# A change to a kernel

A Trainium2 kernel in raw Bass. Each change is traced through the code before it is run; then its result is given, and at the end why.

## The inputs

The reference program's inputs, by name, type and shape:

~~~text
x: float32 [8, 128, 512]
ctx_4096: float32 [8, 128, 512]
mask_BxSxS2_bk0: bool [8, 128, 128]
L0_attn_q_codes: int32 [512, 4096]
L0_attn_q_scales: float32 [4, 4096]
L0_attn_k_codes: int32 [512, 1024]
L0_attn_k_scales: float32 [4, 1024]
L0_attn_v_codes: int32 [512, 1024]
L0_attn_v_scales: float32 [4, 1024]
L0_attn_o_codes: int32 [4096, 512]
L0_attn_o_scales: float32 [32, 512]
L0_xattn_position_bias: float32 [32, 128, 128]
L0_xattn_ln_weight: float32 [512]
L0_xattn_w_q: float32 [4096, 512]
L0_xattn_w_k: float32 [4096, 512]
L0_xattn_w_v: float32 [4096, 512]
L0_xattn_w_out: float32 [512, 4096]
L0_ffn_gate_w: float32 [8, 512]
L0_ffn_lora_A: float32 [8, 64, 512]
L0_ffn_lora_B: float32 [8, 512, 64]
L1_attn_Wq: float32 [512, 512]
L1_attn_Wk: float32 [512, 128]
L1_attn_Wv: float32 [512, 128]
L1_attn_Wo: float32 [512, 512]
L1_xattn_Wq: float32 [512, 4096]
L1_xattn_bq: float32 [4096]
L1_xattn_Wkv: float32 [512, 2048]
L1_xattn_bkv: float32 [2048]
L1_xattn_Wo: float32 [4096, 512]
L1_xattn_bo: float32 [512]
L1_ffn_weight: float32 [512, 512]
L1_ffn_bias: float32 [512]
L1_ffn_lora_A: float32 [3, 16, 512]
L1_ffn_lora_B: float32 [3, 512, 16]
L1_ffn_lora_start_indices: int32 [4]
~~~

## The kernel

This version passes the check below. Parts that the changes do not touch are left out, as marked.

~~~python
from contextlib import ExitStack
import numpy as np
import concourse.bass as bass
from concourse import mybir
F32 = mybir.dt.float32
F32R = mybir.dt.float32r
I32 = mybir.dt.int32
U8 = mybir.dt.uint8
ALU = mybir.AluOpType
ACT = mybir.ActivationFunctionType
AX = mybir.AxisListType
B = 8
S = 128
D = 512
KT = D // 128
NH = 32
HD = 128
HALF = 4
TOK = HALF * S
EPS = 1e-5
MASKED = -1e30
HI, LO = 0, 1
def matmul3(pe, out, stationary, moving, first, last):
    pe.matmul(out, stationary(HI), moving(HI), start=first, stop=False, skip_group_check=True)
    pe.matmul(out, stationary(HI), moving(LO), start=False, stop=False, skip_group_check=True)
    return pe.matmul(out, stationary(LO), moving(HI), start=False, stop=last, skip_group_check=True)
def wait_count(eng, sem, count):
    if isinstance(count, int) and count <= 0:
        return
    eng.wait_ge(sem, count)
# ... lines 31 to 42 left out
class Norm:
    def __init__(self, ctx, sems, nc, name, x, xT, scratch, banks, ident, rms_weight=None, rms_loaded=None):
        self.nc, self.x, self.xT, self.scratch, self.banks, self.ident = nc, x, xT, scratch, banks, ident
        self.rms_weight, self.rms_loaded = rms_weight, rms_loaded
        self.factors = 1 if rms_weight is None else 2
        def small(n, shape):
            return ctx.enter_context(nc.sbuf_tensor(f"{name}_{n}", shape, F32))
        def sem(n):
            return sems.new(f"{name}_{n}")
# ... lines 52 to 69 left out
        self.ready = sem("xt_ready")
    def statistics(self, dve, x_ready=None):
        for h in range(2):
# ... lines 73 to 83 left out
            dve.tensor_scalar(var_eps, var, EPS, None, ALU.add).then_inc(self.var_ready, 1)
# ... lines 85 to 88 left out
    def vector(self, dve):
        if self.rms_weight is not None:
            dve.wait_ge(self.rms_loaded, 16)
        for b in range(B + 1):
            if b < B:
                if b % HALF == 0:
                    dve.wait_ge(self.factor_ready, b // HALF + 1)
# ... lines 96 to 102 left out
    def vector_low(self, dve, b):
# ... lines 104 to 106 left out
        if self.rms_weight is None:
            dve.tensor_tensor(self.xT[:, LO, :, tokens], bank, as_f32(self.xT[:, HI, :, tokens]), ALU.subtract)\
               .then_inc(self.ready, 1)
        else:
# ... lines 111 to 114 left out
            last.then_inc(self.ready, 1)
    def update_x(self, dve):
        rstd = self.factor[:, 0, :]
        dve.tensor_scalar(self.one_plus[:], rstd, 1.0, None, ALU.add)
        dve.tensor_tensor(self.mean_rstd[:], self.mean_var[:, :, 0], rstd, ALU.mult).then_inc(self.update_ready, 1)
# ... lines 120 to 133 left out
    def tensor(self, pe, batches=range(B)):
        for b in batches:
            pe.wait_ge(self.normed, b + 1)
            if b >= 2:
                pe.wait_ge(self.ready, b - 1)
            for k in range(KT):
                last = pe.transpose(self.banks[:, b % 2, k * 128:(k + 1) * 128],
                                    self.scratch[:, b % 2, k * 128:(k + 1) * 128], self.ident[:])
            last.then_inc(self.transposed, 1)
    def scalar(self, act, batches=range(B)):
        if self.rms_weight is not None and batches[0] == 0:
            act.wait_ge(self.rms_loaded, 16)
        for b in batches:
            act.wait_ge(self.transposed, b + 1)
            bank = self.banks[:, b % 2, :].rearrange("p (k t) -> p k t", k=KT)
            tokens = slice(b * S, (b + 1) * S)
            if self.rms_weight is None:
                act.activation(self.xT[:, HI, :, tokens], bank, ACT.Copy).then_inc(self.hi_ready, 1)
            else:
                for k in range(KT):
                    last = act.activation(self.xT[:, HI, k, tokens], bank[:, k, :], ACT.Copy,
                                          scale=self.rms_weight[:, k:k + 1])
                last.then_inc(self.hi_ready, 1)
# ... lines 157 to 208 left out
def attention(nc, sems, name, plan, x, ident, weights, source, rope=None, causal=None, pad_mask=None,
# ... lines 210 to 212 left out
    H, NK, BU, UG, UH = P.heads, P.kv_heads, P.unit_batches, P.group_units, P.half_units
    biases = out_bias
    masked = causal is not None or pad_mask is not None
    with ExitStack() as ctx:
        def sb(n, shape, dt=F32):
            return ctx.enter_context(nc.sbuf_tensor(f"{name}_{n}", shape, dt))
        def pb(n, shape):
            return ctx.enter_context(nc.psum_tensor(f"{name}_{n}", shape, F32))
        def sem(n):
            return sems.new(f"{name}_{n}")
# ... lines 223 to 226 left out
        w_q = sb("w_q", [128, 2, H, D], F32R)
        w_k = sb("w_k", [128, 2, NK, D], F32R)
# ... lines 229 to 252 left out
        norm = Norm(ctx, sems, nc, f"{name}_norm", x, xT, scratch, out_bank, ident, rms_cols, rms_loaded)
# ... lines 254 to 256 left out
        projected = sem("projected")
# ... lines 258 to 272 left out
        attended = sem("attended")
# ... lines 274 to 278 left out
        const_loaded = sem("const_loaded")
# ... lines 280 to 284 left out
        if rope is not None:
            cosine, sine = sb("cosine", [128, S]), sb("sine", [128, S])
            direct = sb("direct", [128, 2, TOK])
            crossed = sb("crossed", [128, 2, TOK])
            rotated, qk_ready = sem("rotated"), sem("qk_ready")
        if causal is not None:
            causal_add = sb("causal_add", [128, S])
# ... lines 292 to 334 left out
        def tasks_at(g, j, fixed):
            ahead, places = P.target(j)
            half = 2 * g + ahead
# ... lines 338 to 345 left out
        def turns_at(g, j, fixed):
            half = 2 * g + j // UH + 1
# ... lines 348 to 356 left out
        def _(sp):
            def load(kind, i, number, slot, of):
# ... lines 359 to 361 left out
                width = weights[kind].shape[2]
# ... lines 363 to 376 left out
            if source is not None:
                for n in range(2 * KT):
                    if n >= RING:
                        sp.wait_ge(context_ready, n - RING + 1)
                    sp.dma_start(context_piece(n)[0], source[n // KT, n % KT]).then_inc(context_loaded[n], 16)
                if pad_mask is None:
                    sp.wait_ge(context_ready, 2 * KT)
            if rope is not None:
                sp.dma_start(cosine[:], rope[0]).then_inc(const_loaded, 16)
                sp.dma_start(sine[:], rope[1]).then_inc(const_loaded, 16)
            if causal is not None:
                sp.dma_start(causal_add[:], causal).then_inc(const_loaded, 16)
            if pad_mask is not None:
                sp.dma_start(mask_bytes[:], pad_mask).then_inc(const_loaded, 16)
# ... lines 391 to 406 left out
        def _(pe):
            norm.tensor(pe, range(HALF))
            def step(g, j, fixed, odd):
# ... lines 410 to 415 left out
                if unit_there(s + 1, fixed):
                    j1 = (j + 1) % UG
                    g1 = g + (j + 1) // UG
                    if j1 % UH == 0:
                        half = 2 * g1 + P.half_of(j1)
                        if rope is not None:
                            wait_count(pe, qk_ready, P.qk_per_half * (half + 1))
                        else:
                            wait_count(pe, task_read, P.PER_HALF * half + P.qk_per_half)
# ... lines 425 to 446 left out
                if unit_there(s, fixed):
# ... lines 448 to 460 left out
                    last.then_inc(attended, 1)
                for kind, i, k, half, number, slot in turns_at(g, j, fixed):
                    wait_count(pe, v_copied, P.kv_heads * half + i + 1)
# ... lines 464 to 466 left out
                    last.then_inc(projected, 1)
                for kind, i, k, half, number, slot in tasks_at(g, j, fixed):
# ... lines 469 to 473 left out
                    if fixed and half < 2:
                        if k == 0:
                            pe.wait_ge(norm.ready, HALF * (half + 1))
                        if source is not None and k == 1:
                            pe.wait_ge(context_ready, KT * (half + 1))
# ... lines 479 to 482 left out
                    last.then_inc(v_projected if kind == "v" else projected, 1)
# ... lines 484 to 491 left out
        def _(act):
            def split_high(args, cycle, odd):
# ... lines 494 to 496 left out
                else:
                    wait_count(act, projected, last_task_use(kind, i, of))
# ... lines 499 to 502 left out
                raw = as_f32(staged[:, slot, 0:D]) if codes else staged[:, slot, 0:D]
# ... lines 504 to 506 left out
                act.activation(weight(kind, i, HI, odd), raw, ACT.Copy).then_inc(chunk_hi, 1)
# ... lines 508 to 511 left out
            def split_context(h):
                for n in range(h * KT, (h + 1) * KT):
                    raw, (k, tokens) = context_piece(n)
                    act.wait_ge(context_loaded[n], 16)
                    act.activation(kvT[:, HI, k, tokens], raw, ACT.Copy).then_inc(context_hi, 1)
# ... lines 517 to 522 left out
            def tasks_high(g, j, fixed):
                for kind, i, k, half, number, slot in tasks_at(g, j, fixed):
                    bank = proj_bank[:, P.bank_of(k), :]
                    if kind in "qk":
                        out = (qT if kind == "q" else kT)[:, HI, slot, i, :]
                        if rope is not None:
                            act.wait_ge(rotated, P.qk_per_half * half + qk_place(k) + 1)
# ... lines 530 to 532 left out
                        act.wait_ge(projected, number + 1)
                        done = task_hi
                    else:
                        out, done = vT[i], v_copied
                        act.wait_ge(v_projected, P.kv_heads * half + i + 1)
                        if context_late and fixed and half == 0:
                            act.wait_ge(context_ready, 2 * KT)
                    if biases is not None:
                        act.activation(out, bank, ACT.Identity, bias=columns[kind][:, i:i + 1]).then_inc(done, 1)
                    else:
                        act.activation(out, bank, ACT.Copy).then_inc(done, 1)
            def step(g, j, fixed, odd):
                s = g * UG + j
                if unit_there(s, fixed):
                    act.wait_ge(probs_transposed, s + 1)
                    act.activation(probsT[:, HI, :], probsT_bank[:], ACT.Copy).then_inc(probsT_hi, 1)
# ... lines 549 to 557 left out
                for kind, i, k, half, number, slot in turns_at(g, j, fixed):
                    act.wait_ge(projected, number + 1)
                    act.activation(v_part(HI, slot, i), v_bank(k), ACT.Copy).then_inc(task_hi, 1)
                if unit_there(s, fixed):
                    act.wait_ge(attended, s + 1)
                    wait_count(act, out_done, s * BU)
                    act.activation(outT[:, HI, :], outT_bank[:], ACT.Copy).then_inc(outT_hi, 1)
# ... lines 565 to 571 left out
        def _(dve):
            def dequantize(chunks, cycle):
                for kind, i, number, slot, of in chunks:
                    dve.wait_ge(chunk_loaded[slot], chunk_load_count(kind, i, cycle))
                    dve.scalar_tensor_tensor(as_f32(staged[:, slot, :]), staged[:, slot, :], 8.0, scales[:, slot, :],
                                              ALU.subtract, ALU.mult).then_inc(dequantized, 1)
# ... lines 578 to 586 left out
            wait_count(dve, const_loaded, 16 * n_consts)
            def step(g, j, fixed, odd):
# ... lines 589 to 593 left out
                if unit_there(s + 1, fixed):
# ... lines 595 to 605 left out
                    if pad_mask is not None:
# ... lines 607 to 609 left out
                        dve.tensor_tensor(out.rearrange("p (b h) k -> p b h k", b=BU),
                                          scores.rearrange("p (b h) k -> p b h k", b=BU),
                                          head_bias[:].unsqueeze(1).broadcast_to(b4), ALU.add).then_inc(biased, 1)
                        wait_count(dve, biased, 2 * s + 3)
                        o4 = out.rearrange("p (b h) k -> p b h k", b=BU)
                        dve.tensor_tensor(o4, o4, pad_add[:, batch:batch + BU, :].unsqueeze(2).broadcast_to(b4),
                                          ALU.add).then_inc(biased, 1)
# ... lines 617 to 619 left out
                    if scale != 1.0:
                        dve.wait_ge(row_max, s + 2)
                        dve.tensor_scalar(exp_bias[:], neg_max[:], scale, None, ALU.mult).then_inc(bias_ready, 1)
                if unit_there(s - 1, fixed):
                    first = P.half_of((j - 1) % UG) * HALF + P.pairs((j - 1) % UG)[0][0]
                    for bi in range(BU):
# ... lines 626 to 628 left out
                        dve.tensor_tensor(xb, out_bank[:, bank, :], xb, ALU.add).then_inc(out_added, 1)
                if codes:
                    dequantize(list(splits_at(g, j, fixed)), g)
                if unit_there(s + 1, fixed):
                    dve.wait_ge(exped, s + 2)
                    dve.reciprocal(inv_sum[:], exp_sum[:]).then_inc(summed, 1)
                    if pad_mask is not None:
                        dve.wait_ge(summed, s + 2)
                        inv2 = inv_sum[:].rearrange("p (b h) -> p b h", b=BU)
                        dve.tensor_tensor(inv2, inv2, row_any[:, batch:batch + BU].unsqueeze(2)
                                          .broadcast_to([128, BU, H]), ALU.mult).then_inc(inv_ready, 1)
                    wait_count(dve, inv_ready, s + 2)
                    dve_probs = probs.rearrange("p (i k) -> p i k", i=4)
                    dve.tensor_tensor(dve_probs, dve_probs, inv_sum[:].unsqueeze(2).broadcast_to([128, 4, S]),
                                      ALU.mult).then_inc(probs_ready, 1)
# ... lines 644 to 647 left out
                if unit_there(s, fixed):
                    dve.wait_ge(outT_hi, s + 1)
                    dve.tensor_tensor(outT[:, LO, :], outT_bank[:], as_f32(outT[:, HI, :]), ALU.subtract)\
                       .then_inc(outT_ready, 1)
                for kind, i, k, half, number, slot in tasks_at(g, j, fixed):
                    bank = proj_bank[:, P.bank_of(k), :]
                    if kind in "qk" and rope is not None:
                        ring = ring_of(k, slot)
                        wait_count(dve, qk_ready, P.qk_per_half * half + qk_place(k) - 1)
                        dve.wait_ge(projected, number + 1)
                        def four(ap):
                            return ap.rearrange("p (b t) -> p b t", b=HALF)
                        for a, z, out in ((0, 128, direct), (64, 128, crossed), (0, 64, crossed)):
                            to = (a, z) if out is direct else ((a + 64) % 128, (a + 64) % 128 + 64)
                            table = cosine if out is direct else sine
                            last = dve.tensor_tensor(four(out[to[0]:to[1], ring, :]), four(bank[a:z]),
                                                     table[a:z, :].unsqueeze(1).broadcast_to([z - a, HALF, S]),
                                                     ALU.mult)
# ... lines 666 to 671 left out
                    if biases is not None:
                        dve.scalar_tensor_tensor(out[:, LO, slot, i, :], bank, columns[kind][:, i:i + 1],
                                                 as_f32(out[:, HI, slot, i, :]), ALU.add, ALU.subtract)\
                           .then_inc(task_read, 1)
                    else:
                        dve.tensor_tensor(out[:, LO, slot, i, :], bank, as_f32(out[:, HI, slot, i, :]),
                                          ALU.subtract).then_inc(task_read, 1)
                if fixed and g < 0 and j == P.first_step and rms_weight is not None:
                    norm.update_x(dve)
# ... lines 681 to 683 left out
            if out_bias is not None:
                dve.wait_ge(out_added, P.units * BU)
                dve.wait_ge(out_bias_loaded, 16)
                for b in range(B):
                    dve.tensor_tensor(x[:, b, :], x[:, b, :], bias_o, ALU.add)
        @block.gpsimd
        def _(pool):
            def split_low(args, odd):
                kind, i, number, slot, of = args
                raw = as_f32(staged[:, slot, 0:D]) if codes else staged[:, slot, 0:D]
                wait_count(pool, chunk_hi, number + 1)
                pool.tensor_tensor(weight(kind, i, LO, odd), raw, as_f32(weight(kind, i, HI, odd)), ALU.subtract).then_inc(chunk_ready, 1)
            norm.gpsimd(pool)
            for args in first_splits():
                split_low(args, 1)
            def split_context(h):
                for n in range(h * KT, (h + 1) * KT):
                    raw, (k, tokens) = context_piece(n)
                    pool.wait_ge(context_hi, n + 1)
                    pool.tensor_tensor(kvT[:, LO, k, tokens], raw, as_f32(kvT[:, HI, k, tokens]),
                                       ALU.subtract).then_inc(context_ready, 1)
            if source is not None:
# ... lines 706 to 708 left out
            def rotate_low(g, j, fixed):
                for kind, i, k, half, number, slot in tasks_at(g, j, fixed):
                    if kind in "qk":
                        out = qT if kind == "q" else kT
                        pool.wait_ge(task_hi, number + 1)
                        pool.tensor_tensor(out[:, LO, slot, i, :], direct[:, ring_of(k, slot), :],
                                           as_f32(out[:, HI, slot, i, :]), ALU.subtract).then_inc(qk_ready, 1)
            def step(g, j, fixed, odd):
                if rope is not None:
                    rotate_low(g - (j == 0), (j - 1) % UG, fixed)
                    for kind, i, k, half, number, slot in tasks_at(g, j, fixed):
                        if kind in "qk":
                            ring = ring_of(k, slot)
                            pool.wait_ge(task_read, number + 1)
                            pool.tensor_tensor(direct[:, ring, :], direct[:, ring, :], crossed[:, ring, :], ALU.add)\
                                .then_inc(rotated, 1)
# ... lines 725 to 729 left out
class Splitter:
    def __init__(self, sems, nc, name):
        self.pieces = []
        self.high_done = sems.new(f"{name}_weight_hi")
        self.ready = sems.new(f"{name}_weight_ready")
    def add(self, loaded, count, raw, high, low):
        self.pieces.append((loaded, count, raw, high, low))
    def scalar(self, act, first=0, end=None):
        for loaded, count, raw, high, _ in self.pieces[first:end]:
            act.wait_ge(loaded, count)
            act.activation(high, raw, ACT.Copy).then_inc(self.high_done, 1)
    def gpsimd(self, pool, first=0, end=None):
        for n, (_, _, raw, high, low) in list(enumerate(self.pieces))[first:end]:
            pool.wait_ge(self.high_done, n + 1)
            pool.tensor_tensor(low, raw, as_f32(high), ALU.subtract).then_inc(self.ready, 1)
def expert_layer(nc, sems, x, ident, gate_w, lora_a, lora_b):
    name, E = "moe", 8
    with ExitStack() as ctx:
        def sb(n, shape, dt=F32):
            return ctx.enter_context(nc.sbuf_tensor(f"{name}_{n}", shape, dt))
        def pb(n, shape):
            return ctx.enter_context(nc.psum_tensor(f"{name}_{n}", shape, F32))
        def sem(n):
            return sems.new(f"{name}_{n}")
# ... lines 754 to 772 left out
        norm = Norm(ctx, sems, nc, f"{name}_norm", x, xT, scratch, norm_bank, ident)
        split = Splitter(sems, nc, name)
        loaded = [sem(f"loaded{i}") for i in range(3)]
        split.add(loaded[0], 16, gate_raw[:], gate[:, HI], gate[:, LO])
        for k in range(KT):
            split.add(loaded[1], 16, a_raw[:, k, :], a[:, HI, k, :], a[:, LO, k, :])
        for k in range(KT):
            split.add(loaded[2], 16, b_raw[:, k, :], b_w[:, HI, k, :], b_w[:, LO, k, :])
# ... lines 781 to 792 left out
        def _(pool):
            pool.iota(rank_first[:], pattern=[[0, B], [-1, E]], base=E, channel_multiplier=0,
                      allow_small_or_imprecise_dtypes=True).then_inc(rank_set, 1)
            split.gpsimd(pool)
            norm.gpsimd(pool)
        @block.scalar
        def _(act):
            split.scalar(act)
            norm.scalar(act)
            act.wait_ge(shifted_ready, 1)
            act.activation(prob[:], shifted[:], ACT.Exp).then_inc(exped, 1)
            for b in range(B):
                act.wait_ge(hidden_transposed, b + 1)
                act.activation(hiddenT[:, HI, b % 2, :], hiddenT_bank[:], ACT.Copy).then_inc(hiddenT_hi, 1)
        @block.tensor
        def _(pe):
            norm.tensor(pe)
            pe.wait_ge(split.ready, 1)
            pe.wait_ge(norm.ready, B)
            for b in range(B):
                tok = slice(b * S, (b + 1) * S)
# ... lines 814 to 817 left out
            pe.wait_ge(split.ready, 1 + 2 * KT)
            for b in range(B + 1):
                if b < B:
                    tok = slice(b * S, (b + 1) * S)
# ... lines 822 to 836 left out
                if b < B:
                    pe.wait_ge(hidden_scaled, b + 1)
                    for k in range(KT):
                        last = pe.transpose(hiddenT_bank[:, k * 128:(k + 1) * 128],
                                            hidden[:, b % 2, k * 128:(k + 1) * 128], ident[:])
                    last.then_inc(hidden_transposed, 1)
        @block.vector
        def _(dve):
            norm.statistics(dve)
            norm.vector(dve)
            done = 0
            def chain(instruction):
                nonlocal done
                done += 1
                instruction.then_inc(small, 1)
                dve.wait_ge(small, done)
# ... lines 853 to 859 left out
            chain(dve.tensor_reduce(total[:], prob[:], AX.X, ALU.add))
            chain(dve.reciprocal(inverse[:], total[:]))
            chain(dve.tensor_tensor(prob[:], prob[:], wide(inverse), ALU.mult))
            dve.wait_ge(rank_set, 1)
            left = prob
            for n in range(2):
                chain(dve.tensor_reduce(best[n][:], left[:], AX.X, ALU.max))
                chain(dve.tensor_tensor(equal[:], left[:], wide(best[n]), ALU.is_equal))
                chain(dve.tensor_tensor(key[:], equal[:], rank_first[:], ALU.mult))
                chain(dve.tensor_reduce(best_key[:], key[:], AX.X, ALU.max))
                chain(dve.tensor_tensor(chosen[n][:], key[:], wide(best_key), ALU.is_equal))
                if n == 0:
                    chain(dve.scalar_tensor_tensor(rest[:], chosen[0][:], -2.0, prob[:], ALU.mult, ALU.add))
                    left = rest
            chain(dve.tensor_tensor(total[:], best[0][:], best[1][:], ALU.add))
            chain(dve.reciprocal(inverse[:], total[:]))
            for n in range(2):
                chain(dve.tensor_tensor(best[n][:], best[n][:], inverse[:], ALU.mult))
                chain(dve.tensor_tensor(chosen[n][:], chosen[n][:], wide(best[n]), ALU.mult))
            chain(dve.tensor_tensor(expert_weight[:], chosen[0][:], chosen[1][:], ALU.add))
            for b in range(B + 1):
                if b < B:
# ... lines 882 to 884 left out
                    dve.tensor_tensor(hidden[:, b % 2, :].rearrange("p (e r) -> p e r", e=E),
                                      hidden_bank[:].rearrange("p (e r) -> p e r", e=E),
                                      expert_weight[:, b, :].unsqueeze(2).broadcast_to([128, E, D // E]),
                                      ALU.mult).then_inc(hidden_scaled, 1)
                    dve.wait_ge(hiddenT_hi, b + 1)
                    dve.tensor_tensor(hiddenT[:, LO, b % 2, :], hiddenT_bank[:], as_f32(hiddenT[:, HI, b % 2, :]),
                                      ALU.subtract).then_inc(hiddenT_ready, 1)
                if b >= 1:
                    dve.wait_ge(y_done, b)
                    dve.tensor_tensor(x[:, b - 1, :], y_bank[:, (b - 1) % 2, :], x[:, b - 1, :], ALU.add)\
                       .then_inc(y_added, 1)
def adapter_layer(nc, sems, x, ident, weight, bias, lora_a, lora_b, starts, out):
    name, N, R = "ffn", 3, 16
    with ExitStack() as ctx:
        def sb(n, shape, dt=F32):
            return ctx.enter_context(nc.sbuf_tensor(f"{name}_{n}", shape, dt))
        def pb(n, shape):
            return ctx.enter_context(nc.psum_tensor(f"{name}_{n}", shape, F32))
        def sem(n):
            return sems.new(f"{name}_{n}")
# ... lines 905 to 924 left out
        norm = Norm(ctx, sems, nc, f"{name}_norm", x, xT, scratch, norm_bank, ident)
        split = Splitter(sems, nc, name)
        loaded = [sem(f"loaded{i}") for i in range(2)]
        split.add(loaded[0], 16, a_raw[:], a[:, HI], a[:, LO])
        for k in range(KT):
            split.add(loaded[1], 16, w_raw[:, k, :], w[:, HI, k, :], w[:, LO, k, :])
# ... lines 931 to 947 left out
        def _(pool):
# ... lines 949 to 952 left out
            norm.gpsimd(pool)
            split.gpsimd(pool)
        @block.scalar
        def _(act):
            split.scalar(act)
            norm.scalar(act)
            for b in range(B):
# ... lines 960 to 962 left out
                act.activation(lowT[:, b % 2, :], lowT_bank[0:N * R, b % 2, 0:S], ACT.Copy).then_inc(lowT_ready, 1)
        @block.tensor
        def _(pe):
            norm.tensor(pe)
            pe.wait_ge(small_loaded, 48)
            pe.wait_ge(split.ready, 1 + KT)
            pe.wait_ge(norm.ready, B)
            def down(b):
                tok = slice(b * S, (b + 1) * S)
# ... lines 972 to 976 left out
            for b in range(B):
                tok = slice(b * S, (b + 1) * S)
# ... lines 979 to 985 left out
                pe.transpose(lowT_bank[0:N * R, b % 2, 0:S], low[:, b % 2, :], ident[:]).then_inc(low_transposed, 1)
# ... lines 987 to 994 left out
        def _(dve):
            norm.statistics(dve)
            norm.vector(dve)
# ... lines 998 to 1004 left out
            dve.tensor_reduce(segment[:], begun[:], AX.X, ALU.add).then_inc(small, 1)
# ... lines 1006 to 1009 left out
            for b in range(B):
                dve.tensor_tensor(x[:, b, :], x[:, b, :], bias_all[:], ALU.add).then_inc(biased, 1)
            def scale_low(b):
# ... lines 1013 to 1015 left out
                dve.tensor_tensor(low[:, b % 2, :].rearrange("p (n r) -> p n r", n=N),
                                  low_bank[:, b % 2, 0:N * R].rearrange("p (n r) -> p n r", n=N),
                                  adapter_on[:, b, :].unsqueeze(2).broadcast_to([128, N, R]), ALU.mult)\
                   .then_inc(low_scaled, 1)
            scale_low(0)
            for b in range(B):
                if b + 1 < B:
                    scale_low(b + 1)
# ... lines 1024 to 1030 stand in the diff
    UNITS = UNITS_OF_PAIR * BATCH_PAIRS
    with ExitStack() as ctx:
        def sb(n, shape, dt=F32):
            return ctx.enter_context(nc.sbuf_tensor(f"{name}_{n}", shape, dt))
        def pb(n, shape):
            return ctx.enter_context(nc.psum_tensor(f"{name}_{n}", shape, F32))
        def sem(n):
            return sems.new(f"{name}_{n}")
        xT = sb("xT", [128, 2, KT, B * S], F32R)
        probs = sb("probs", [128, 3, D])
        scratch = vT = probs[:, 0:2, :]
# ... lines 1042 to 1049 stand in the diff
        kT = sb("kT", [128, 2, 2, B * S], F32R)
        v_tok = sb("v_tok", [128, B, 2, KV * HW])
        cos_q, sin_q, cos_k, sin_k = (sb(n, [128, S]) for n in ("cos_q", "sin_q", "cos_k", "sin_k"))
        causal_add, parity = sb("causal_add", [128, S]), sb("parity", [128, 2])
        direct, crossed = sb("direct", [128, TOK]), sb("crossed", [128, TOK])
        neg_max = sb("neg_max", [128, 2, 4])
        exp_sum, inv_sum = sb("exp_sum", [128, 3, 4]), sb("inv_sum", [128, 3, 4])
        probsT = sb("probsT", [128, 2, 512])
        heads_outT = sb("heads_outT", [128, 2, T, 2 * S], F32R)
        pair_banks = [pb("proj_bank", [128, 2, 512]), pb("score_bank", [128, 2, 512]), pb("probsT_bank", [128, 2, 512])]
        proj_bank, score_bank, probsT_bank = pair_banks
        out_bank = pb("out_bank", [128, 2, 512])
        norm = Norm(ctx, sems, nc, f"{name}_norm", x, xT, scratch, proj_bank, ident)
# ... lines 1063 to 1092 stand in the diff
        v_zeroed, inverted, scaled = sem("v_zeroed"), sem("inverted"), sem("scaled")
        probsT_ready = [sem("probsT_even"), sem("probsT_odd")]
        tile_hi, tile_ready, y_done, y_added = (sem(n) for n in ("tile_hi", "tile_ready", "y_done", "y_added"))
        block = ctx.enter_context(nc.Block())
        def unit(u):
            return u // UNITS_OF_PAIR, u // 4 % 4, u % 4
# ... lines 1099 to 1140 stand in the diff
                        last = pe.transpose(out_bank[:, b // HALF, (b % HALF) * 128:(b % HALF + 1) * 128],
                                            vT[:, b // HALF, (b % HALF) * S:(b % HALF + 1) * S], ident[:])
                    last.then_inc(v_done, 1)
            pe.wait_ge(v_ready, 2)
            pe.wait_ge(part_ready, len(tasks))
            def step(u):
                if u + 3 < UNITS:
                    pair, t, group = unit(u + 3)
                    rows32 = slice(32 * group, 32 * group + 32)
                    wait_count(pe, biased, u + 2)
                    for bi in range(2):
                        tok = slice((2 * pair + bi) * S, (2 * pair + bi + 1) * S)
# ... lines 1153 to 1155 left out
                if 0 <= u < UNITS:
                    pe.wait_ge(scaled, u + 1)
                    wait_count(pe, probsT_ready[u % 2], u // 2)
                    for i in range(4):
                        last = pe.transpose(probsT_bank[:, u % 2, i * S:(i + 1) * S],
                                            probs[:, u % 3, i * S:(i + 1) * S], ident[:])
                    last.then_inc(transposed, 1)
                v = u - 1
                if 0 <= v < UNITS:
                    pair, t, group = unit(v)
                    tile = v // 4
                    rows32 = slice(32 * group, 32 * group + 32)
# ... lines 1168 to 1175 left out
                    last.then_inc(attended, 1)
                n = y_at(u)
                if n is not None:
                    pe.wait_ge(tile_ready, T * (n // 2 + 1))
                    wait_count(pe, y_added, n - 1)
                    pe.wait_ge(split.ready, N_EARLY + KT)
                    for t in range(T):
                        last = matmul3(pe, proj_bank[:, n % 2, :],
                                       lambda p: heads_outT[:, p, t, (n % 2) * S:(n % 2 + 1) * S],
                                       lambda p: w_o[:, p, t, :], t == 0, t == T - 1)
                    last.then_inc(y_done, 1)
            for u in STEPS:
# ... lines 1188 to 1200 stand in the diff
                    last = act.activation(qT[:, HI, t, tok], direct[:], ACT.Copy)
                else:
                    for par in range(2):
                        last = act.activation(kT[:, HI, par, tok], direct[:], ACT.Copy, scale=parity[:, par:par + 1])
                last.then_inc(part_hi, 1)
                if n == 1:
                    act.wait_ge(v_done, 1)
                    act.wait_ge(v_zeroed, 1)
                    def heads(ap):
                        return ap.rearrange("p b (j s d) -> p b j s d", s=2, d=HW)
                    for i in range(2):
                        for par in range(2):
                            last = act.activation(heads(v_tok[:, i * HALF:(i + 1) * HALF, par, :])[:, :, :, par, :],
                                                  heads(out_bank[:, i, :].rearrange("p (b n) -> p b n", b=HALF))
                                                  [:, :, :, par, :], ACT.Copy)
                        last.then_inc(v_ready, 1)
            split.scalar(act, N_EARLY)
            def step(u):
                if 0 <= u < UNITS and u % 2 == 0:
                    act.wait_ge(transposed, u + 1)
                    wait_count(act, attended, u - 1)
                    act.activation(probsT[:, 0, :], probsT_bank[:, 0, :], ACT.Copy).then_inc(probsT_ready[0], 1)
                if u + 3 < UNITS:
                    act.wait_ge(maxed, u + 4)
                    wait_count(act, transposed, u + 1)
                    for i in range(4):
                        last = act.activation(probs[:, u % 3, i * S:(i + 1) * S],
                                              masked_scores[:, (u + 3) % 2, i * S:(i + 1) * S], ACT.Exp,
                                              bias=neg_max[:, (u + 3) % 2, i:i + 1],
                                              accum_out=exp_sum[:, u % 3, i:i + 1])
# ... lines 1231 to 1237 stand in the diff
            for u in STEPS:
                step(u)
        @block.vector
# ... lines 1241 to 1256 stand in the diff
                dve.wait_ge(part_hi, n + 1)
                if kind == "q":
                    dve.tensor_tensor(qT[:, LO, t, tok], direct[:], as_f32(qT[:, HI, t, tok]), ALU.subtract)\
                       .then_inc(part_ready, 1)
                else:
                    for par in range(2):
                        last = dve.scalar_tensor_tensor(kT[:, LO, par, tok], direct[:], parity[:, par:par + 1],
                                                        as_f32(kT[:, HI, par, tok]), ALU.mult, ALU.subtract)
                    last.then_inc(part_ready, 1)
            def step(u):
                if u + 3 < UNITS:
# ... lines 1268 to 1271 left out
                    dve.tensor_tensor(out, scores, causal_add[:].unsqueeze(1).broadcast_to([128, 4, S]), ALU.add)\
# ... lines 1273 to 1275 left out
                if 0 <= u + 2 < UNITS:
                    dve.wait_ge(exped, u + 3)
                    wait_count(dve, scaled, u)
                    dve.reciprocal(inv_sum[:, (u + 2) % 3, :], exp_sum[:, (u + 2) % 3, :]).then_inc(inverted, 1)
                if 0 <= u < UNITS and u % 2 == 1:
                    dve.wait_ge(transposed, u + 1)
                    wait_count(dve, attended, u - 1)
                    dve.tensor_copy(probsT[:, 1, :], probsT_bank[:, 1, :]).then_inc(probsT_ready[1], 1)
                tile = tile_at(u)
                if tile is not None:
# ... lines 1286 to 1292 stand in the diff
            for u in STEPS:
                step(u)
        @block.gpsimd
        def _(pool):
            norm.gpsimd(pool)
            split.gpsimd(pool, 0, N_EARLY)
            pool.memset(v_tok[:], 0.0).then_inc(v_zeroed, 1)
            for n in range(len(tasks)):
                pool.wait_ge(products, n + 1)
                pool.tensor_tensor(direct[:], direct[:], crossed[:], ALU.add).then_inc(rotated, 1)
            split.gpsimd(pool, N_EARLY)
            for u in range(UNITS):
                pool.wait_ge(inverted, u + 1)
                p4 = probs[:, u % 3, :].rearrange("p (i k) -> p i k", i=4)
                pool.tensor_tensor(p4, p4, inv_sum[:, u % 3, :].unsqueeze(2).broadcast_to([128, 4, S]), ALU.mult)\
                    .then_inc(scaled, 1)
def decoder(nc, a, out):
    with ExitStack() as ctx:
        x = ctx.enter_context(nc.sbuf_tensor("x_stream", [128, B, D], F32))
        ident = ctx.enter_context(nc.sbuf_tensor("ident", [128, 128], F32))
        ident_loaded = ctx.enter_context(nc.semaphore("ident_loaded"))
        sems = Semaphores(nc)
        with nc.Block() as block:
            @block.sync
            def _(sp):
                sp.dma_start(ident[:], a["ident"]).then_inc(ident_loaded, 16)
                sp.wait_ge(ident_loaded, 16)
        attention(nc, sems, "a0", Plan(shared_kv=True), x, ident,
                  {"q": a["q0"], "k": a["k0"], "v": a["v0"], "o": a["o0"], "q_scales": a["q0_scales"],
                   "k_scales": a["k0_scales"], "v_scales": a["v0_scales"], "o_scales": a["o0_scales"]},
                  None, rope=(a["cos0"], a["sin0"]), causal=a["causal"], codes=True, scale=HD ** -0.5,
                  x_dram=a["x"])
        sems.clear()
        attention(nc, sems, "c0", Plan(shared_kv=False), x, ident,
                  {"q": a["cq0"], "k": a["ck0"], "v": a["cv0"], "o": a["co0"]}, a["context"],
                  pad_mask=a["mask"], position_bias=a["position_bias"], rms_weight=a["ln_weight"])
        sems.clear()
# ... lines 1330 to 1336 stand in the diff
                  out_bias=a["bo1"], scale=HD ** -0.5)
        sems.clear()
        adapter_layer(nc, sems, x, ident, a["ffn_w"], a["ffn_bias"], a["ffn_a"], a["ffn_b"], a["starts"], out)
def _tables(np):
    f = np.float32
    pos = np.arange(S, dtype=f)
    inv = (f(1.0) / f(10000.0) ** (np.arange(0, HD, 2, dtype=f) / f(HD))).astype(f)
    angle = inv[:, None] * pos[None, :]
    cos0 = np.concatenate([np.cos(angle), np.cos(angle)]).astype(f)
    sin0 = np.concatenate([np.sin(angle), -np.sin(angle)]).astype(f)
    width = 16
    idx = np.arange(0, width, 2, dtype=f) / f(width)
    freq = (f(1.0 / (2.0 * np.pi)) * f(500000.0) ** (-idx)).astype(f)
    low, high, length, factor = 1.0, 4.0, 1024, 32.0
    scaled = np.where(freq < low / length, freq / f(factor), freq)
    smooth = np.clip((f(length) * freq - f(low)) / f(high - low), 0.0, 1.0).astype(f)
    mixed = (f(1.0) - smooth) * (freq / f(factor)) + smooth * freq
    freq = np.where((freq >= low / length) & (freq <= high / length), mixed, scaled).astype(f)
    phase = (f(2.0 * np.pi) * pos[:, None] * freq[None, :]).astype(f).T
    cos1 = np.tile(np.concatenate([np.cos(phase), np.cos(phase)]), (8, 1)).astype(f)
    sin1 = np.tile(np.concatenate([-np.sin(phase), np.sin(phase)]), (8, 1)).astype(f)
# ... lines 1358 to 1366 stand in the diff
        return c(w.reshape(KT, 128, heads, HD).transpose(2, 1, 0, 3).reshape(heads, 128, KT * HD))
    def rotary(w, heads):
        return w.reshape(w.shape[0], heads, HD // 2, 2).transpose(0, 1, 3, 2).reshape(w.shape[0], heads * HD)
    def scale_rows(s, heads):
        return c(s.reshape(KT, heads, HD).transpose(1, 0, 2).reshape(heads, KT * HD))
    def whole(w):
        return c(w.reshape(-1, 128, w.shape[1]).transpose(1, 0, 2))
    def with_bias(w, bias):
        return c(np.concatenate([w, bias.reshape(w.shape[0], 128, 1)], axis=2))
    wkv, bkv = t["L1_xattn_Wkv"], t["L1_xattn_bkv"]
    kv = wkv.shape[1] // 2
    context = t["ctx_4096"].transpose(2, 0, 1).reshape(KT, 128, 2, TOK)
    return {
# ... lines 1380 to 1388 left out
        "ln_weight": c(t["L0_xattn_ln_weight"].reshape(KT, 128).T),
        "cq0": chunks(t["L0_xattn_w_q"].T, NH), "ck0": chunks(t["L0_xattn_w_k"].T, NH),
        "cv0": chunks(t["L0_xattn_w_v"].T, NH), "co0": c(t["L0_xattn_w_out"].T.reshape(NH, 128, D)),
        "gate": whole(t["L0_ffn_gate_w"].T), "moe_a": whole(t["L0_ffn_lora_A"].reshape(-1, D).T),
# ... lines 1393 to 1399 left out
        "ffn_w": whole(t["L1_ffn_weight"].T), "ffn_bias": c(t["L1_ffn_bias"]),
        "ffn_a": whole(t["L1_ffn_lora_A"].reshape(-1, D).T),
# ... lines 1402 to 1404 left out
def kernel(**inputs):
# ... lines 1406 to 1412 left out
    handles = {name: nc.dram_tensor(f"in_{name}", v.shape, _mybir.dt.from_np(v.dtype), kind="ExternalInput").ap()
# ... lines 1414 to 1418 left out
~~~

## The check

Each version is built for the chip and then run in the instruction-level simulator with its race detector on. The run must end, and the outputs must be finite and agree with the reference within bounds. A version can fail by a data race, a semaphore race, a deadlock, NaN or inf, wrong values, a read of memory that it has not written, or a refusal by the build. The simulator fills memory that was never written with NaN and refuses most reads of bytes that still belong to an earlier tile.

## Change 1, to the kernel above

~~~diff
--- before.py
+++ after.py
@@ -1024,7 +1024,7 @@
                 dve.wait_ge(y_done, b + 1)
                 dve.wait_ge(biased, b + 1)
                 dve.tensor_tensor(x[:, b, :], y_bank[:, b % 2, :], x[:, b, :], ALU.add).then_inc(y_added, 1)
-def small_attention(nc, sems, x, ident, w_q_dram, w_k_dram, w_v_dram, w_o_dram, rope_q, rope_k, causal, parities):
+def small_attention(nc, sems, x, ident, w_q_dram, w_k_dram, w_v_dram, w_o_dram, rope_q, rope_k, causal, parities, swap_dram):
     name, T, HW, KV = "small", 4, 16, 8
     UNITS_OF_PAIR = 16
     BATCH_PAIRS = B // 2
@@ -1042,8 +1042,10 @@
         masked_scores = sb("masked_scores", [128, 2, D])
         raw = sb("raw", [128, KT, D])
         k_raw, v_raw = sb("k_raw", [128, KT, 128]), sb("v_raw", [128, KT, 128])
-        w_q = sb("w_q", [128, 2, 2, KT, T * 128], F32R)
-        w_k = sb("w_k", [128, 2, 2, KT, 128], F32R)
+        w_q = sb("w_q", [128, 2, KT, T * 128], F32R)
+        w_k = sb("w_k", [128, 2, KT, 128], F32R)
+        swap = sb("swap", [128, 128])
+        plain = sb("plain", [128, 3, TOK])
         w_v = sb("w_v", [128, 2, KT, 128], F32R)
         w_o = sb("w_o", [128, 2, KT, D], F32R)
         qT = sb("qT", [128, 2, T, B * S], F32R)
@@ -1063,30 +1065,20 @@
         split = Splitter(sems, nc, name)
         k_loaded, v_loaded, q_loaded, o_loaded, const_loaded = (sem(n) for n in (
             "k_loaded", "v_loaded", "q_loaded", "o_loaded", "const_loaded"))
-        half = HW // 2
-        def rows(ap):
-            return ap.rearrange("p k (j s d) -> p k j s d", s=2, d=half)
-        split.add(k_loaded, 16, k_raw[:], w_k[:, HI, 0], w_k[:, LO, 0])
-        for s in range(2):
-            split.add(k_loaded, 16, rows(k_raw[:])[:, :, :, 1 - s], rows(w_k[:, HI, 1])[:, :, :, s],
-                      rows(w_k[:, LO, 1])[:, :, :, s])
+        split.add(k_loaded, 16, k_raw[:], w_k[:, HI], w_k[:, LO])
         split.add(v_loaded, 16, v_raw[:], w_v[:, HI], w_v[:, LO])
+        N_KV = len(split.pieces)
         for k in range(KT):
             def tiles(ap):
                 return ap.rearrange("p (t j d) -> p t j d", t=T, j=KV)
-            source = raw[:, k, :].rearrange("p (j t d) -> p t j d", t=T, j=KV)
-            split.add(q_loaded, 16, source, tiles(w_q[:, HI, 0, k]), tiles(w_q[:, LO, 0, k]))
-            for s in range(2):
-                part = slice(s * half, (s + 1) * half)
-                other = slice((1 - s) * half, (2 - s) * half)
-                split.add(q_loaded, 16, source[..., other], tiles(w_q[:, HI, 1, k])[..., part],
-                          tiles(w_q[:, LO, 1, k])[..., part])
+            split.add(q_loaded, 16, raw[:, k, :].rearrange("p (j t d) -> p t j d", t=T, j=KV),
+                      tiles(w_q[:, HI, k]), tiles(w_q[:, LO, k]))
         N_EARLY = len(split.pieces)
         for k in range(KT):
             split.add(o_loaded, 16, raw[:, k, :], w_o[:, HI, k], w_o[:, LO, k])
         tasks = [("k", 0, h) for h in range(2)] + [("q", t, h) for h in range(2) for t in range(T)]
-        projected, products, rotated, part_hi, part_ready = (sem(n) for n in (
-            "projected", "products", "rotated", "part_hi", "part_ready"))
+        projected, copied, swapped, products, rotated, part_hi, part_ready = (sem(n) for n in (
+            "projected", "copied", "swapped", "products", "rotated", "part_hi", "part_ready"))
         vT_done, vT_copied, v_done, v_ready = sem("vT_done"), sem("vT_copied"), sem("v_done"), sem("v_ready")
         scored, biased, maxed, exped, transposed, attended = (sem(n) for n in (
             "scored", "biased", "maxed", "exped", "transposed", "attended"))
@@ -1099,42 +1091,49 @@
         def head(t, group, par):
             return 4 * (2 * group + par) + t
         def tile_at(u):
-            return u // 4 - 1 if 0 < u <= UNITS and u % 4 == 0 else None
+            return u // 4 - 1 if u > 4 and u % 4 == 1 else None
         def y_at(u):
             done = u - UNITS_OF_PAIR
-            return 2 * (done // UNITS_OF_PAIR) + done % UNITS_OF_PAIR - 2 \
-                if done > 0 and done % UNITS_OF_PAIR in (2, 3) else None
-        STEPS = range(-3, UNITS + 4)
+            return 2 * (done // UNITS_OF_PAIR) + done % UNITS_OF_PAIR - 3 \
+                if done > 0 and done % UNITS_OF_PAIR in (3, 4) else None
+        STEPS = range(-3, UNITS + 6)
         @block.sync
         def _(sp):
             sp.dma_start(k_raw[:], w_k_dram).then_inc(k_loaded, 16)
             sp.dma_start(v_raw[:], w_v_dram).then_inc(v_loaded, 16)
             sp.dma_start(raw[:], w_q_dram).then_inc(q_loaded, 16)
             for to, of in ((cos_q, rope_q[0]), (sin_q, rope_q[1]), (cos_k, rope_k[0]), (sin_k, rope_k[1]),
-                           (causal_add, causal), (parity, parities)):
+                           (causal_add, causal), (parity, parities), (swap, swap_dram)):
                 sp.dma_start(to[:], of).then_inc(const_loaded, 16)
             sp.wait_ge(split.ready, N_EARLY)
             sp.dma_start(raw[:], w_o_dram).then_inc(o_loaded, 16)
         @block.tensor
         def _(pe):
-            norm.tensor(pe)
-            pe.wait_ge(norm.ready, B)
-            pe.wait_ge(split.ready, N_EARLY)
             for h in range(2):
+                norm.tensor(pe, range(h * HALF, (h + 1) * HALF))
+                pe.wait_ge(split.ready, N_KV)
+                pe.wait_ge(norm.ready, HALF * (h + 1))
                 for k in range(KT):
                     last = matmul3(pe, out_bank[:, h, :], lambda p: w_v[:, p, k, :],
                                    lambda p: xT[:, p, k, h * TOK:(h + 1) * TOK], k == 0, k == KT - 1)
                 last.then_inc(vT_done, 1)
-            for n, (kind, t, h) in enumerate(tasks):
-                if n >= 3:
-                    pe.wait_ge(products, n - 2)
-                for swapped in range(2):
+            pe.wait_ge(const_loaded, 16 * 7)
+            for n in range(len(tasks) + 1):
+                if n < len(tasks):
+                    kind, t, h = tasks[n]
+                    if n == 2:
+                        pe.wait_ge(split.ready, N_EARLY)
+                    wait_count(pe, products, n - 2)
                     for k in range(KT):
-                        last = matmul3(pe, pair_banks[n % 3][:, swapped, :],
-                                       (lambda p: w_k[:, p, swapped, k, :]) if kind == "k" else
-                                       (lambda p: w_q[:, p, swapped, k, t * 128:(t + 1) * 128]),
+                        last = matmul3(pe, pair_banks[n % 3][:, 0, :],
+                                       (lambda p: w_k[:, p, k, :]) if kind == "k" else
+                                       (lambda p: w_q[:, p, k, t * 128:(t + 1) * 128]),
                                        lambda p: xT[:, p, k, h * TOK:(h + 1) * TOK], k == 0, k == KT - 1)
-                last.then_inc(projected, 1)
+                    last.then_inc(projected, 1)
+                if n >= 1:
+                    pe.wait_ge(copied, n)
+                    pe.matmul(pair_banks[(n - 1) % 3][:, 1, :], swap[:], plain[:, (n - 1) % 3, :], start=True,
+                              stop=True).then_inc(swapped, 1)
                 if n == 1:
                     pe.wait_ge(vT_copied, 2)
                     for b in range(B):
@@ -1188,13 +1187,21 @@
                 step(u)
         @block.scalar
         def _(act):
-            split.scalar(act, 0, N_EARLY)
+            split.scalar(act, 0, N_KV)
             norm.scalar(act)
+            split.scalar(act, N_KV, N_EARLY)
             for h in range(2):
                 act.wait_ge(vT_done, h + 1)
                 act.activation(vT[:, h, :], out_bank[:, h, :], ACT.Copy).then_inc(vT_copied, 1)
-            act.wait_ge(const_loaded, 16 * 6)
+            act.wait_ge(const_loaded, 16 * 7)
+            def copy_plain(n):
+                act.wait_ge(projected, n + 1)
+                wait_count(act, swapped, n - 2)
+                act.activation(plain[:, n % 3, :], pair_banks[n % 3][:, 0, :], ACT.Copy).then_inc(copied, 1)
+            copy_plain(0)
             for n, (kind, t, h) in enumerate(tasks):
+                if n + 1 < len(tasks):
+                    copy_plain(n + 1)
                 tok = slice(h * TOK, (h + 1) * TOK)
                 act.wait_ge(rotated, n + 1)
                 if kind == "q":
@@ -1231,7 +1238,7 @@
                     last.then_inc(exped, 1)
                 tile = tile_at(u)
                 if tile is not None:
-                    act.wait_ge(attended, u)
+                    act.wait_ge(attended, 4 * (tile + 1))
                     wait_count(act, y_done, 2 * (tile // T))
                     act.activation(heads_outT[:, HI, tile % T, :], out_bank[:, tile % 2, 0:2 * S], ACT.Copy)\
                        .then_inc(tile_hi, 1)
@@ -1241,16 +1248,16 @@
         def _(dve):
             norm.statistics(dve)
             norm.vector(dve)
-            dve.wait_ge(const_loaded, 16 * 6)
+            dve.wait_ge(const_loaded, 16 * 7)
             def four(ap):
                 return ap.rearrange("p (b t) -> p b t", b=HALF)
             def table(ap):
                 return ap[:].unsqueeze(1).broadcast_to([128, HALF, S])
             for n, (kind, t, h) in enumerate(tasks):
                 cos, sin = (cos_q, sin_q) if kind == "q" else (cos_k, sin_k)
-                dve.wait_ge(projected, n + 1)
+                dve.wait_ge(swapped, n + 1)
                 wait_count(dve, part_ready, n)
-                dve.tensor_tensor(four(direct[:]), four(pair_banks[n % 3][:, 0, :]), table(cos), ALU.mult)
+                dve.tensor_tensor(four(direct[:]), four(plain[:, n % 3, :]), table(cos), ALU.mult)
                 dve.tensor_tensor(four(crossed[:]), four(pair_banks[n % 3][:, 1, :]), table(sin), ALU.mult)\
                    .then_inc(products, 1)
                 tok = slice(h * TOK, (h + 1) * TOK)
@@ -1286,7 +1293,7 @@
                     dve.wait_ge(tile_hi, tile + 1)
                     dve.tensor_tensor(heads_outT[:, LO, tile % T, :], out_bank[:, tile % 2, 0:2 * S],
                                       as_f32(heads_outT[:, HI, tile % T, :]), ALU.subtract).then_inc(tile_ready, 1)
-                n = y_at(u)
+                n = y_at(u - 1)
                 if n is not None:
                     dve.wait_ge(y_done, n + 1)
                     dve.tensor_tensor(x[:, n, :], proj_bank[:, n % 2, :], x[:, n, :], ALU.add).then_inc(y_added, 1)
@@ -1330,7 +1337,7 @@
         expert_layer(nc, sems, x, ident, a["gate"], a["moe_a"], a["moe_b"])
         sems.clear()
         small_attention(nc, sems, x, ident, a["q1"], a["k1"], a["v1"], a["o1"], (a["cos1q"], a["sin1q"]),
-                        (a["cos1k"], a["sin1k"]), a["causal"], a["parities"])
+                        (a["cos1k"], a["sin1k"]), a["causal"], a["parities"], a["swap"])
         sems.clear()
         attention(nc, sems, "c1", Plan(shared_kv=True), x, ident,
                   {"q": a["cq1"], "k": a["ck1"], "v": a["cv1"], "o": a["co1"]}, a["context"],
@@ -1358,9 +1365,11 @@
     causal = np.where(np.tril(np.ones((S, S), bool)), 0.0, MASKED).astype(f)
     kv = np.arange(128) // width
     parities = np.stack([kv % 2 == 0, kv % 2 == 1], axis=1).astype(f)
+    swap = np.eye(128, dtype=f)[np.arange(128) ^ (width // 2)]
     quarter = f(width ** -0.5)
     return {"cos0": cos0, "sin0": sin0, "cos1q": cos1 * quarter, "sin1q": sin1 * quarter, "cos1k": cos1,
-            "sin1k": sin1, "causal": causal, "ident": np.eye(128, dtype=f), "parities": parities}
+            "sin1k": sin1, "causal": causal, "ident": np.eye(128, dtype=f), "parities": parities,
+            "swap": swap}
 def _layout(np, t):
     c = np.ascontiguousarray
     def chunks(w, heads):
~~~

### Trace

1. The hunks in order:
- `small_attention` gains the argument `swap_dram`.
- `w_q` and `w_k` lose their swapped copy. `swap` [128,128] and `plain` [128,3,TOK] are new in SBUF.
- The `Splitter` list shrinks. `N_KV` is new, and so are semaphores `copied` and `swapped`.
- `tile_at`, `y_at` and `STEPS` are re-timed, and a seventh constant DMA is added.
- The PE does norm and V projection by halves. Each task projects once into `pair_banks[n % 3][:, 0]`, then multiplies by `swap` into `[:, 1]`.
- ACT splits in three parts and gains `copy_plain`. Its tile wait becomes `attended >= 4 * (tile + 1)`.
- DVE waits on `swapped` and reads `plain`. The addition of y uses `y_at(u - 1)`.
- The decoder passes `a["swap"]`, and `_tables` builds it.

2. Space and operands. Per partition `w_q` falls from 32768 to 16384 bytes and `w_k` from 8192 to 4096. `swap` adds 512 and `plain` adds 6144, so the total shrinks. The swap matmul takes two F32 SBUF operands and writes 512 fp32 columns, exactly one 2 KiB PSUM bank, which the Trainium skill's PSUM page gives as the limit for one matmul. It has its own start and stop, and bank `[:, 1]` carries no other open group. The new operands are legal.

3. Values. `np.eye(128)[np.arange(128) ^ 8]` has a one at (i, i^8), so it is symmetric and `swap.T @ plain` exchanges the 8-wide halves of each 16 rows. The removed splits did the same, with `half = 8`. In `w_q` a tile is (j d) = 8 × 16, so the partition order agrees. `_tables` returns the key `swap`, and the DMA writes the tile before `const_loaded` reaches 112. All seven transfers share that semaphore, and every printed wait asks for the full 112, so no partial count is trusted.

4. Can the early `pe.wait_ge(split.ready, N_KV)` stall? `N_KV` is 2 and `N_EARLY` is 6. ACT splits pieces 0 and 1 before `norm.scalar`, giving `high_done` 2. Pool runs `norm.gpsimd` first, and its body is left out. The printed `vector` waits for `factor_ready` per half and loops to B + 1, which suggests that DVE fills `scratch` and Pool makes only the factors; the deciding lines are left out. On that reading Pool needs nothing from the PE's second half, and `split.ready` reaches 2. The first half also needs `norm.ready >= 4`, and batches 0 to 3 are exactly columns 0 to 511 of `xT`.

5. `vT` aliases `scratch`. ACT writes `vT` only after `norm.scalar` has waited for `transposed` 8, so all PE reads of `scratch` are over. The PE's first write of `pair_banks[0]` follows `norm.ready >= 8`, so the norm's reads of that bank are finished as well.

6. Task loop, n = 0: the PE projects into pair 0, `projected` 1. ACT's `copy_plain(0)` writes `plain[:, 0]`, `copied` 1. At n = 1 the PE projects into pair 1, waits for `copied` 1, swaps into `pair_banks[0][:, 1]` and gives `swapped` 1. DVE multiplies, `products` 1, and Pool adds, `rotated` 1. ACT meanwhile runs `copy_plain(1)` on `projected` 2, then passes `rotated` 1. At n = 2, `split.ready >= 6` is met, because ACT split pieces 2 to 5 before the V copies.

7. Reuse, n = 3: the PE waits for `products` 1 before pair 0, having passed `copied` 3 only later but `copied` 1 already. Is DVE's read of `plain[:, 0]` ordered before `copy_plain(3)`? ACT waits for `projected` 4, which follows `products` 1; `rotated` 2 orders it again. The PE's own read is covered by `swapped` 1. At the final trip n = 10 the PE waits for `copied` 10 and gives `swapped` 10. The loop drains without a cycle.

8. The schedule functions. `UNITS` = 16 × 4 = 64. `tile_at(5)` = 0, `tile_at(9)` = 1, and `tile_at(65)` = 15, the last real tile. `y_at(19)` = 0, `y_at(20)` = 1, `y_at(67)` = 6, `y_at(68)` = 7. DVE adds y 7 at u = 69, so `STEPS = range(-3, 70)` has to reach 69.

9. Middle trip: tile 3 is made at u = 17, then y 0 at u = 19 asks for `tile_ready >= 4`, which is met. Tile 4 at u = 21 waits for `y_done` 2, given by y at u = 19 and 20. These close.

10. Does `tile_at` stop after tile 15? The old form had `0 < u <= UNITS`. The new one is `u // 4 - 1 if u > 4 and u % 4 == 1 else None`, without an upper bound. At u = 69, 69 % 4 is 1 and 69 // 4 - 1 is 16, so a seventeenth tile appears.

11. ACT at u = 69 then issues `act.wait_ge(attended, 4 * (tile + 1))`, which is `attended >= 68`. The PE gives `last.then_inc(attended, 1)` only under `if 0 <= v < UNITS`, once for each v from 0 to 63. The final value is 64. The other ACT wait, `y_done >= 8`, can be met, but 68 cannot.

12. DVE takes the same tile and waits for `tile_hi >= 17`. ACT stops before that increment. DVE's addition for y 7 stands after this wait in the same step, so it never runs either. The PE has no tile branch and finishes, so nobody can raise `attended`.

13. Weighing: the new accesses to `plain` and the pair banks are ordered by `copied`, `swapped`, `products` and `rotated`. The unbounded `tile_at` is met on every schedule at u = 69 of the small attention layer. The forecast is a hang with ACT waiting for 68 while the count rests at 64.

Verdict before the run: it deadlocks (chance of passing: 3 in 100).

### Result

The version deadlocked.

~~~text
DeadlockException: Deadlock detected!
simulate(): machine quiescent with 7 timeline(s) still parked — deadlock:
  The program has branches, so an instruction said to be still to come may never run.
  Core 0: ACT is stuck at I-10931 (EventSemaphore, just before kernel.py:1243): small_attended (Sem133) is 64 and must be >= 68. Everything found on this core that adds to it has run; PE I-10281 (Matmult, kernel.py:1171) is the last in program order.
  Core 0: PE is stuck at I-11894 (EventSemaphore, just after kernel.py:26): barrier_Pool_Activation_PE_DVE_SP_release (Sem97) is 0 and must be >= 1. PL I-11901 (EventSemaphore, just before kernel.py:38) would add 4, but comes 1 instruction after I-11900, where PL is stuck; 4 more instructions would add to it.
  Core 0: PL is stuck at I-11900 (EventSemaphore, just before kernel.py:38): barrier_Pool_Activation_PE_DVE_SP_gather (Sem96) is 2 and must be >= 4. SP I-11910 (Drain, just before kernel.py:363) would add 1, but comes 1 instruction after I-11898, where SP is stuck; 17 more instructions would add to it.
  Core 0: SP is stuck at I-11898 (EventSemaphore, just after kernel.py:1109): barrier_Pool_Activation_PE_DVE_SP_release (Sem97) is 0 and must be >= 1. PL I-11901 (EventSemaphore, just before kernel.py:38) would add 4, but comes 1 instruction after I-11900, where PL is stuck; 4 more instructions would add to it.
  Core 0: DVE is stuck at I-11706 (TensorTensor, kernel.py:1294): small_tile_hi (Sem139) is 16 and must be >= 17. ACT I-10932 (Activation, kernel.py:1243) would add 1, but comes 1 instruction a
~~~

## Trying a fix

Steps 10 to 12 found this fault: `tile_at` has no upper bound. In the message ACT's `small_attended` is 64 of 68, and DVE's `small_tile_hi` is 16 of 17. A repair must end the tiles at `u = UNITS + 1`; shortening `STEPS` would lose y 7.

~~~diff
--- before.py
+++ after.py
@@ -1092,5 +1092,5 @@
             return 4 * (2 * group + par) + t
         def tile_at(u):
-            return u // 4 - 1 if u > 4 and u % 4 == 1 else None
+            return u // 4 - 1 if 4 < u <= UNITS + 1 and u % 4 == 1 else None
         def y_at(u):
             done = u - UNITS_OF_PAIR
~~~

The bound 65 keeps `tile_at(65)` = 15 and gives None at u = 69, so ACT and DVE issue exactly 16 tiles and DVE reaches the addition of y 7. `y_at` yields only 0 to 7 within `STEPS`, so it needs no bound. The patch adds no storage and no increment. What remains is a wrong value or a fault in a later layer that the deadlock hid; the printed waits make either unlikely. Chance of passing: 92 in 100.

The patched version passed the check.

The pass confirms that tile 16 was the only fault the check found, and that the later layers, which the deadlock had hidden, pass too; the patched version was not run on a chip. The patch cures the fault and gives up no overlap and no part of the change. "A repair must end the tiles at `u = UNITS + 1`" is right about the last tile, but as a demand on the bound it is too strict: no tile falls on u = 66 to 68, so any bound from 65 to 68 would do.

## Why change 1 failed

An engine may wait only for a count that the increments in the program can reach. That is arithmetic from the code, and the run bears it out.

Before the change, `tile_at` had the bound `0 < u <= UNITS`, and the steps also ended at u = 67, one short of the next multiple of four. Either was enough to keep tile 16 away; the change removed both.

A chip would hang too (not run): the Trainium skill's page on debugging hangs lists unsatisfiable semaphore waits as a cause.

The trace in hindsight. The forecast was right. Steps 10 and 11 decided it, and step 12 holds as well. Step 4 rested on left-out lines of `norm.gpsimd`, guessing that Pool needs nothing from the second half of the PE's norm. The runs settle only that no stall occurs there; they do not show what Pool does. The ordering claims of step 7 fit the pass of the patched version, which leaves the waits on `plain` and the pair banks as the change wrote them.

To carry over. When a schedule is shifted and its step range lengthened, evaluate each index function at every step past the last real unit, and compare the waits it produces with the final semaphore counts.
